# Mixture-of-experts second projection moved from plain fp32 to three-pass float32r, with split hidden activations and split second weights

A Trainium2 kernel in raw Bass, reviewed for correctness before it was run.

## The reference

~~~python
import numpy as np
import jax
import jax.numpy as jnp
def _softmax(x, axis=-1):
    return jax.nn.softmax(x, axis=axis)
def _gelu(x):
    return jax.nn.gelu(x, approximate=True)
def _silu(x):
    return jax.nn.silu(x)
def _sigmoid(x):
    return jax.nn.sigmoid(x)
def _layernorm(x, axis=-1, eps=1e-05):
    m = jnp.mean(x, axis=axis, keepdims=True)
    v = jnp.var(x, axis=axis, keepdims=True)
    return (x - m) / jnp.sqrt(v + eps)
def _scatter_add(tgt, idx, src, axis=0):
    return tgt.at[idx].add(src)
def _segment_sum(src, seg, n):
    return jax.ops.segment_sum(src, seg, n)
kernel_name = 'mk_adaln_d1_jaxref_r8_3ce4e8'
def setup_inputs(seed: int=0):
    np.random.seed(seed)
    _w = jnp.asarray
    def _L0_attn_setup():
        import jax, jax.numpy as jnp
        import numpy as np
        B, S, D = (4, 256, 128)
        H = 16
        HD = D // H
        key = jax.random.key(seed)
        ks = jax.random.split(key, 5)
        x = jax.random.normal(ks[0], (B, S, D), dtype=jnp.float32)
        w_qkv = jax.random.normal(ks[1], (3 * D, D), dtype=jnp.float32) * (1.0 / np.sqrt(D))
        b_qkv = jax.random.normal(ks[2], (3 * D,), dtype=jnp.float32) * 0.01
        w_out = jax.random.normal(ks[3], (D, D), dtype=jnp.float32) * (1.0 / np.sqrt(D))
        b_out = jax.random.normal(ks[4], (D,), dtype=jnp.float32) * 0.01
        return {'x': x, 'w_qkv': w_qkv, 'b_qkv': b_qkv, 'w_out': w_out, 'b_out': b_out}
    _L0_attn_in = _L0_attn_setup()
    def _L0_ffn_setup():
        import jax, jax.numpy as jnp
        import numpy as np
        import math
        DMODEL = 128
        DFF = 512
        NUM_EXPERTS = 8
        TOPK = 2
        CAP_FACTOR = 1.25
        EPS = 1.1920929e-07
        def _trunc_normal(key, shape, fan_in, scale=1.0):
            std = scale * (1.0 / fan_in) ** 0.5
            return jax.random.truncated_normal(key, -2.0, 2.0, shape, jnp.float32) * std
        key = jax.random.key(seed)
        ks = jax.random.split(key, 5)
        return {'x': jax.random.normal(ks[0], (2, 256, DMODEL), jnp.float32), 'router_weight': _trunc_normal(ks[1], (NUM_EXPERTS, DMODEL), DMODEL), 'ff_pre_act_weight': _trunc_normal(ks[2], (NUM_EXPERTS, DFF, DMODEL), DMODEL), 'gate_weight': _trunc_normal(ks[3], (NUM_EXPERTS, DFF, DMODEL), DMODEL), 'ff_post_act_weight': _trunc_normal(ks[4], (NUM_EXPERTS, DMODEL, DFF), DFF)}
    _L0_ffn_in = _L0_ffn_setup()
    _L0_c = _w((lambda *s: np.random.randn(*s).astype(np.float32) * 0.05)(4, 128))
    _L0_wmod = _w((lambda *s: np.random.randn(*s).astype(np.float32) * 0.05)(128, 6 * 128) * 128 ** (-0.5))
    _d = {'L0_attn_x': _L0_attn_in['x'], 'L0_attn_w_qkv': _L0_attn_in['w_qkv'], 'L0_attn_b_qkv': _L0_attn_in['b_qkv'], 'L0_attn_w_out': _L0_attn_in['w_out'], 'L0_attn_b_out': _L0_attn_in['b_out'], 'L0_ffn_router_weight': _L0_ffn_in['router_weight'], 'L0_ffn_ff_pre_act_weight': _L0_ffn_in['ff_pre_act_weight'], 'L0_ffn_gate_weight': _L0_ffn_in['gate_weight'], 'L0_ffn_ff_post_act_weight': _L0_ffn_in['ff_post_act_weight'], 'L0_c': _L0_c, 'L0_wmod': _L0_wmod}
    _x0 = _d['L0_attn_x']
    _d['L0_attn_x'] = jax.random.normal(jax.random.fold_in(jax.random.key(seed), 1), (4, 1024, 128), dtype=_x0.dtype)
    del _x0
    return _d
def reference(L0_attn_x, L0_attn_w_qkv, L0_attn_b_qkv, L0_attn_w_out, L0_attn_b_out, L0_ffn_router_weight, L0_ffn_ff_pre_act_weight, L0_ffn_gate_weight, L0_ffn_ff_post_act_weight, L0_c, L0_wmod):
    def _L0_attn_ref(x, w_qkv, b_qkv, w_out, b_out):
        import jax, jax.numpy as jnp
        import numpy as np
        B, S, D = (4, 256, 128)
        H = 16
        HD = D // H
        b, s, d = x.shape
        qkv = x @ w_qkv.T + b_qkv
        q, k, v = jnp.split(qkv, 3, axis=2)
        q = q.reshape(b, s, H, HD).transpose(0, 2, 1, 3)
        k = k.reshape(b, s, H, HD).transpose(0, 2, 1, 3)
        v = v.reshape(b, s, H, HD).transpose(0, 2, 1, 3)
        att = jnp.einsum('bhqd,bhkd->bhqk', q, k) / np.sqrt(HD)
        causal = jnp.tril(jnp.ones((s, s), dtype=bool))
        att = jnp.where(causal[None, None], att, -jnp.inf)
        att = jax.nn.softmax(att, axis=-1)
        y = jnp.einsum('bhqk,bhkd->bhqd', att, v)
        y = y.transpose(0, 2, 1, 3).reshape(b, s, d)
        return y @ w_out.T + b_out
    def _L0_ffn_ref(x, router_weight, ff_pre_act_weight, gate_weight, ff_post_act_weight):
        import jax, jax.numpy as jnp
        import numpy as np
        import math
        DMODEL = 128
        DFF = 512
        NUM_EXPERTS = 8
        TOPK = 2
        CAP_FACTOR = 1.25
        EPS = 1.1920929e-07
        def _trunc_normal(key, shape, fan_in, scale=1.0):
            std = scale * (1.0 / fan_in) ** 0.5
            return jax.random.truncated_normal(key, -2.0, 2.0, shape, jnp.float32) * std
        orig_shape = x.shape
        h = x.reshape(-1, DMODEL)
        T = h.shape[0]
        logits = jnp.einsum('th,eh->te', h, router_weight)
        probs = jax.nn.softmax(logits.astype(jnp.float32), axis=-1)
        topk_probs, selected = jax.lax.top_k(probs, TOPK)
        topk_probs = topk_probs / jnp.maximum(topk_probs.sum(-1, keepdims=True), EPS)
        flat_tokens = jnp.repeat(jnp.arange(T), TOPK)
        flat_experts = selected.reshape(-1)
        flat_weights = topk_probs.reshape(-1)
        A = T * TOPK
        capacity = max(1, math.ceil(CAP_FACTOR * A / NUM_EXPERTS))
        weight_order = jnp.argsort(-flat_weights, stable=True)
        grouped_order = jnp.argsort(flat_experts[weight_order], stable=True)
        sort_order = weight_order[grouped_order]
        se = flat_experts[sort_order]
        st = flat_tokens[sort_order]
        sw = flat_weights[sort_order]
        counts = jnp.bincount(se, length=NUM_EXPERTS)
        offsets = jnp.cumsum(counts) - counts
        slot = jnp.arange(A) - offsets[se]
        keep = slot < capacity
        sw = jnp.where(keep, sw, 0.0)
        token_wsum = jnp.zeros(T, jnp.float32).at[st].add(sw)
        kept_w = sw / jnp.maximum(token_wsum[st], EPS)
        FC = NUM_EXPERTS * capacity
        dispatch = jnp.where(keep, se * capacity + slot, FC)
        expert_inputs = jnp.zeros((FC + 1, DMODEL), x.dtype).at[dispatch].set(h[st])
        expert_inputs = expert_inputs[:FC].reshape(NUM_EXPERTS, capacity, DMODEL)
        pre = jnp.einsum('ech,edh->ecd', expert_inputs, ff_pre_act_weight)
        gate = jnp.einsum('ech,edh->ecd', expert_inputs, gate_weight)
        expert_out = jnp.einsum('ecd,ehd->ech', pre * jax.nn.silu(gate), ff_post_act_weight)
        eo_flat = jnp.concatenate([expert_out.reshape(FC, DMODEL), jnp.zeros((1, DMODEL), x.dtype)], axis=0)
        updates = eo_flat[dispatch] * kept_w.astype(x.dtype)[:, None]
        out = jnp.zeros((T, DMODEL), x.dtype).at[st].add(updates)
        return out.reshape(orig_shape)
    x = L0_attn_x
    mod = (_silu(L0_c) @ L0_wmod).reshape(L0_c.shape[0], 6, 1, -1)
    sa, ca, ga, sb, cb, gb = (mod[:, 0], mod[:, 1], mod[:, 2], mod[:, 3], mod[:, 4], mod[:, 5])
    ga = (2 * (ga >= 0) - 1) * jnp.maximum(jnp.abs(ga), 0.25)
    gb = (2 * (gb >= 0) - 1) * jnp.maximum(jnp.abs(gb), 0.25)
    h = _layernorm(x, axis=-1) * (1 + ca) + sa
    x = x + ga * _L0_attn_ref(h, L0_attn_w_qkv, L0_attn_b_qkv, L0_attn_w_out, L0_attn_b_out)
    h = _layernorm(x, axis=-1) * (1 + cb) + sb
    x = x + gb * _L0_ffn_ref(h, L0_ffn_router_weight, L0_ffn_ff_pre_act_weight, L0_ffn_gate_weight, L0_ffn_ff_post_act_weight)
    return x
_drawn_inputs = setup_inputs
def setup_inputs(seed=0):
    import zlib
    import numpy as np
    out = dict(_drawn_inputs(seed))
    spreads = {}
    factors = {'L0_attn_b_qkv': 8.0, 'L0_attn_b_out': 8.0}
    for name, (base, spread) in spreads.items():
        noise = np.random.default_rng([zlib.crc32(name.encode()), seed]).standard_normal(out[name].shape)
        drawn = base * np.exp(spread * noise) if base else spread * noise
        out[name] = jnp.asarray(drawn.astype(out[name].dtype))
    for name, factor in factors.items():
        out[name] = (out[name] * factor).astype(out[name].dtype)
    return out
~~~

## The kernel before

This version passed the check below.

Parts that the change does not touch are left out, as marked.

~~~python
from contextlib import ExitStack
import concourse.bass as bass
from concourse import mybir
ALU = mybir.AluOpType
ACT = mybir.ActivationFunctionType
F32 = mybir.dt.float32
BF16 = mybir.dt.bfloat16
F32R = mybir.dt.float32r
I32 = mybir.dt.int32
AX = mybir.AxisListType
P = 128
NB, S, D = 4, 1024, 128
H, HD = 16, 8
GH = 4
NG = H // GH
NN = NB * NG
T = NB * S
NT = T // P
BT = S // P
NE, F = 8, 512
CAP = 1280
SLOTS = NE * CAP
ST = CAP // P
FC = F // P
CH = ((0, 4), (4, 4), (8, 2))
ROW = D + 2
EPS_LN = 1e-5
EPS = 1.1920929e-07
NEG = -1e30
FAR = 1048576.0
SCALE = float(HD) ** -0.5
QUNITS = [
# ... lines 33 to 42 left out
NQU = 2 * len(QUNITS)
KUNITS = [
# ... lines 45 to 54 left out
NK = len(KUNITS)
NKU = GH * NK
NP = 3
NP2 = GH // 2
KR, KM = 48, 51
# ... lines 60 to 62 left out
MASKED = [any(diagonal(p) for p in kind) for kind in KUNITS]
NMASK = sum(MASKED)
QSTEP = [-7 + u * 32 // NQU for u in range(NQU)]
EARLY = sum(q < 0 for q in QSTEP)
NSTEP, MSTEP = 24, 29
def after(engine, semaphore, count):
    if not (isinstance(count, int) and count <= 0):
        engine.wait_ge(semaphore, count)
def build(nc, x, wqkvT, bqkv, bv, woT, bout, rT, w1T, wgT, w2T, cT, wmod, out):
    with ExitStack() as ctx:
        def sb(name, shape, dt=F32):
            return ctx.enter_context(nc.sbuf_tensor(name, shape, dt))
        def sem(name):
            return ctx.enter_context(nc.semaphore(name))
        def dram(name, shape, dt=F32):
            return nc.dram_tensor(name, shape, dt, kind="Internal").ap()
# ... lines 79 to 154 left out
        maskb = sb("maskb", [P, NE, NT], BF16)
        w_raw = [early[:, i * 3 * F:(i + 1) * 3 * F] for i in range(2)]
        attention = ExitStack()
        stack = attention.enter_context(nc.sbuf_tensor("stack", [P, 2 * NG * S], F32))
        prob_all = attention.enter_context(nc.sbuf_tensor("prob_all", [P, NP * GH * 512], F32))
# ... lines 160 to 171 left out
        def rt(by_expert=False):
            i = next(tile_no)
            v = prob_all[:, i * 256:(i + 1) * 256]
            return v.rearrange("p (e t) -> p e t", e=NE) if by_expert else v.rearrange("p (t e) -> p t e", e=NE)
        eq, wa, wb = (rt() for _ in range(3))
        wsel, cmp_, keep, rank, slot, scan1, excl = (rt(True) for _ in range(7))
        prod = rt()
        attention.close()
        w_h, w_l = ([sb(f"w_{n}{i}", [P, 2 * F], F32R) for i in range(2)] for n in "hl")
        x_h, x_l = ([sb(f"x_{n}{i}", [P, CAP], F32R) for i in range(2)] for n in "hl")
        flat_vals = vals[:].rearrange("p n t d -> p (n t d)")
        flat_ys = ys[:].rearrange("p n t d -> p (n t d)")
        NX = ST * ROW
        xr = [flat_vals[:, i * NX:(i + 1) * NX].rearrange("p (s r) -> p s r", s=ST) for i in range(2)]
        yo = [flat_ys[:, i * CAP:(i + 1) * CAP].rearrange("p (s d) -> p s d", s=ST) for i in range(2)]
        dest_of = [sb(f"dest_of{i}", [P, ST], I32) for i in range(2)]
        weight_of = [sb(f"weight_of{i}", [P, ST]) for i in range(2)]
        sg = [hT[i] for i in range(2)]
        hid = [sb(f"hid{i}", [P, FC, 512]) for i in range(2)]
        g1 = vals[:].rearrange("p n t d -> p (n t d)").rearrange("p (t d) -> p t d", d=D)
        psum = ctx.enter_context(nc.psum_tensor("psum", [P, 8, 512], F32))
        x_in = [sem(f"x_in{q}") for q in range(4)]
        w_in, wmod_in = sem("w_in"), sem("wmod_in")
        consts_ready, fill_ready, filled = sem("consts_ready"), sem("fill_ready"), sem("filled")
        exp_c, one_c, rec_c, silu_c, wide_c = (sem(n) for n in ("exp_c", "one_c", "rec_c", "silu_c", "wide_c"))
        modcol_mm, modcol_ready, modrow_mm, modrow_copied = (
            sem(n) for n in ("modcol_mm", "modcol_ready", "modrow_mm", "modrow_copied"))
        gates_ready = sem("gates_ready")
        ln_stats, ln_aggr, ln_eps, ln_rstd, ln_norm = (
            sem(n) for n in ("ln_stats", "ln_aggr", "ln_eps", "ln_rstd", "ln_norm"))
        xT_mm, hT_ready, qk_mm, v_mm = (sem(n) for n in ("xT_mm", "hT_ready", "qk_mm", "v_mm"))
        part_hi, part_res, part_mid, part_lo, v_ready = (
            sem(n) for n in ("part_hi", "part_res", "part_mid", "part_lo", "v_ready"))
        parts_out = [sem(f"parts_out{i}") for i in range(2)]
        stacks_clear, v_staged = sem("stacks_clear"), sem("v_staged")
        staged = [sem(f"staged{i}") for i in range(NG)]
        q_scores, maxed, k_scores, exped, masked = (
# ... lines 209 to 211 left out
        m_step, mT_mm, mT_copied, m_rows = (sem(n) for n in ("m_step", "mT_mm", "mT_copied", "m_rows"))
        pool_waited, act_waited, dve_waited = sem("pool_waited"), sem("act_waited"), sem("dve_waited")
        gates_folded, y_cont, yT_mm, yT_ready, proj_mm, bias_in, x1_ready = (
            sem(n) for n in ("gates_folded", "y_cont", "yT_mm", "yT_ready", "proj_mm", "bias_in", "x1_ready"))
# ... lines 216 to 218 left out
        logit_mm, logit_ready, route_step, lg_shifted, exp_l, chosen, prefix_mm, prefix_read, idx_ready, scattered = (
            sem(n) for n in ("logit_mm", "logit_ready", "route_step", "lg_shifted", "exp_l", "chosen", "prefix_mm",
                             "prefix_read", "idx_ready", "scattered"))
        last_norm = sem("last_norm")
        iotas, rev_ready, dest_ready, dest_in = (sem(n) for n in ("iotas", "rev_ready", "dest_ready", "dest_in"))
        redo_ready, last_step, redo_step, chosen_part, chosen_mm, above_part, above_mm = (
            sem(n) for n in ("redo_ready", "last_step", "redo_step", "chosen_part", "chosen_mm", "above_part",
                             "above_mm"))
        bis_step, bis_part, bis_count, redo_prefix_in, redo_prefix_mm, redo_idx, redo_rows, resent, dispatched = (
            sem(n) for n in ("bis_step", "bis_part", "bis_count", "redo_prefix_in", "redo_prefix_mm", "redo_idx",
                             "redo_rows", "resent", "dispatched"))
        rows_in = [sem(f"rows_in{i}") for i in range(2)]
        weights_in = [sem(f"weights_in{i}") for i in range(2)]
        w_high, w_low, rT_mm, x_high, x_low, dest_kept = (
            sem(n) for n in ("w_high", "w_low", "rT_mm", "x_high", "x_low", "dest_kept"))
        gate_mm = sem("gate_mm")
        up_mm, silu_ready, hid_ready, down_mm, y_ready = (
            sem(n) for n in ("up_mm", "silu_ready", "hid_ready", "down_mm", "y_ready"))
        w2_in = [sem(f"w2_in{i}") for i in range(2)]
        sent = [sem(f"sent{i}") for i in range(2)]
        res_in = [sem(f"res_in{b}") for b in range(NB)]
        gated, row_weights = (sem(n) for n in ("gated", "row_weights"))
        finished = [sem(f"finished{b}") for b in range(NB)]
        ended = sem("ended")
        block = ctx.enter_context(nc.Block())
        QB = [0, 2]
        KB = [4, 5]
        PV, MISC = 6, 7
        def masks_before(kind):
            return sum(MASKED[:kind])
        @block.sync
        def _(sp):
            sp.dma_start(ct[:], cT).then_inc(wmod_in, 16)
            sp.dma_start(wmod_s[:], wmod).then_inc(wmod_in, 16)
            def load_x(c):
                sp.dma_start(xs[:, 8 * c:8 * c + 8, :],
                             x.rearrange("b (t p) d -> p (b t) d", p=P)[:, 8 * c:8 * c + 8, :]).then_inc(x_in[c], 16)
# ... lines 256 to 309 left out
            def load_second_weights(e, q):
                sp.dma_start(w_raw[q][:, 2 * F:3 * F].rearrange("p (c d) -> p c d", c=FC),
                             w2T[bass.ds(e, 1), :, :].rearrange("e (c p) h -> p (e c) h", p=P)
                             ).then_inc(w2_in[q], 16)
            def load_rows(e, q):
                sp.dma_start(xr[q], slot_rows[bass.ds(e * CAP, CAP), :].rearrange("(s p) r -> p s r", p=P)
# ... lines 316 to 327 left out
                group(0, m, True)
            with sp.Fori(1, NB - 1) as b:
                for m in range(NG):
                    group(b, m, True)
            for m in range(NG - 1):
                group(NB - 1, m, False)
            sp.wait_ge(k_scores, NN * NKU)
            sp.wait_ge(dispatched, 1)
            for q in range(2):
                load_rows(q, q)
            with sp.Fori(0, 3) as j:
                for q in range(2):
                    e = j * 2 + q
                    sp.wait_ge(w_low, e + 1)
                    load_weights(e + 2, q)
                    sp.wait_ge(rT_mm, e * 3 + 3)
                    sp.wait_ge(dest_kept, e + 1)
                    load_rows(e + 2, q)
                    sp.wait_ge(down_mm, e * 3 + 3)
                    load_second_weights(e + 2, q)
            for q in range(2):
                sp.wait_ge(sent[q], 4 * 16 * ST)
            for b in range(NB):
                sp.dma_start(g1[:, b * BT:b * BT + BT, :],
                             sums[b * S:b * S + S, :].rearrange("(t p) d -> p t d", p=P)).then_inc(res_in[b], 16)
            for b in (0, 2, 1, 3):
                sp.wait_ge(finished[b], 1)
                sp.dma_start(out[b].rearrange("(t p) d -> p t d", p=P), g1[:, b * BT:b * BT + BT, :]
                             ).then_inc(ended, 16)
            sp.wait_ge(ended, 16 * NB)
        @block.gpsimd
        def _(pool):
            nc.gpsimd.memset(fill[:], 0.0).then_inc(fill_ready, 1)
            pool.wait_ge(fill_ready, 1)
            nc.gpsimd.memset(fill[:, D:D + 1].bitcast(I32), int(FAR)).then_inc(fill_ready, 2)
            nc.gpsimd.memset(mhalf[:], -0.5).then_inc(consts_ready, 1)
            for m in (identf, identb):
# ... lines 365 to 400 left out
            def low_parts(b):
                for half in range(2):
                    for j in range(2):
                        pool.wait_ge(part_mid, b * 4 + 2 * half + j + 1)
                        pool.sem_inc(pool_waited, 1)
                        nc.gpsimd.tensor_tensor(parts[b % 2][half][j][:, 2, :], pres[half][j], parts[b % 2][half][j][:, 1, :],
                                                ALU.subtract).then_inc(part_lo, 1)
            low_parts(0)
            for b in range(1, NB - 1):
# ... lines 410 to 439 left out
            def gather_heads(b):
                pool.wait_ge(o_norm, b * (2 * NG) + 2 * NG)
                pool.sem_inc(pool_waited, 1)
                for half in range(2):
                    nc.gpsimd.tensor_copy(
# ... lines 445 to 455 left out
            def second_norm(b, half):
# ... lines 457 to 466 left out
                pool.wait_ge(h2_step, c * 3 + 2)
                pool.sem_inc(pool_waited, 1)
                nc.gpsimd.tensor_tensor(h, h, modrow[:, bass.ds(b, 1), 2, :].to_broadcast([P, 4, D]), ALU.mult
                                        ).then_inc(h2_step, 1)
                pool.wait_ge(h2_step, c * 3 + 3)
                pool.sem_inc(pool_waited, 1)
                nc.gpsimd.tensor_tensor(h, h, modrow[:, bass.ds(b, 1), 1, :].to_broadcast([P, 4, D]), ALU.add
                                        ).then_inc(h2_ready, 1)
            def keep_rows(b, half):
                c = b * 2 + half
                h = rows[:, 0, 4 * half:4 * half + 4, 0:D]
                pool.wait_ge(h2_ready, c + 1)
                pool.sem_inc(pool_waited, 1)
                nc.gpsimd.tensor_copy(rows[:, 1, 4 * half:4 * half + 4, 0:D], h).then_inc(h2_kept, 1)
                nc.gpsimd.tensor_copy(kept_rows[:, bass.ds(c * 4, 4), :], h).then_inc(h2_kept, 1)
# ... lines 482 to 484 left out
            def scatter(b):
# ... lines 486 to 489 left out
                pool.wait_ge(filled, 32 * NG)
                pool.sem_inc(pool_waited, 1)
                for t in range(BT):
                    for k in range(2):
# ... lines 494 to 496 left out
            def group(b, m, last, mix):
                n = b * NG + m
                for kind in range(NK):
                    if MASKED[kind]:
                        pool.wait_ge(exped, n * NKU + GH * kind + GH)
                        pool.sem_inc(pool_waited, 1)
                        done = [p for p in KUNITS[kind] if diagonal(p)]
                        for piece in done:
# ... lines 505 to 509 left out
                    if kind == 2:
                        if not last:
                            after(pool, pv_done, n * NK)
                            pool.sem_inc(pool_waited, 1)
                            stage_v(n + 1, (m + 1) % 2)
                        if mix and m == 0:
# ... lines 516 to 549 left out
            def low_weights(e, q):
                pool.wait_ge(w_high, e + 1)
                pool.sem_inc(pool_waited, 1)
                nc.gpsimd.tensor_tensor(w_l[q][:], w_raw[q][:, 0:2 * F], w_h[q][:].bitcast(F32), ALU.subtract).then_inc(w_low, 1)
            for q in range(2):
                low_weights(q, q)
# ... lines 556 to 578 left out
            def send(j, q, before_it):
                e = j * 2 + q
                after(pool, sent[1 - q], (before_it + q) * (16 * ST))
                for n, (s0, ns) in enumerate(CH):
                    pool.wait_ge(y_ready, e * 3 + n + 1)
                    pool.sem_inc(pool_waited, 1)
                    for st in range(s0, s0 + ns):
                        nc.gpsimd.indirect_dma_start(
# ... lines 587 to 603 left out
        def _(pe):
# ... lines 605 to 719 left out
            def prefix_counts(b, bank):
                pe.wait_ge(chosen, b + 1)
                m = maskbb[:].rearrange("p e t -> p (e t)")
                nc.tensor.matmul(psum[:, bank, 0:64], before[:], m, start=True, stop=True)
                nc.tensor.matmul(psum[:, bank, 64:128], onesb[:], m, start=True, stop=True).then_inc(prefix_mm, 1)
            def group(b, m, first, more, mix):
                n = b * NG + m
# ... lines 727 to 832 left out
            with pe.If(again > 0):
                with pe.Fori(0, 30) as i:
                    pe.wait_ge(bis_part, i + 1)
                    nc.tensor.matmul(psum[:, 0, 0:NE], onesb[:], part8[:], start=True, stop=True).then_inc(bis_count, 1)
                pe.wait_ge(above_part, 1)
                nc.tensor.matmul(psum[:, 3, 0:NE], onesb[:], part8[:], start=True, stop=True).then_inc(above_mm, 1)
                for k in range(2):
                    pe.wait_ge(redo_prefix_in, k + 1)
                    m = maskb[:].rearrange("p e t -> p (e t)")
                    nc.tensor.matmul(psum[:, 1 + k, 0:256], before[:], m, start=True, stop=True)
                    nc.tensor.matmul(psum[:, 1 + k, 256:512], onesb[:], m, start=True, stop=True
                                     ).then_inc(redo_prefix_mm, 1)
            def turn_rows(e, q, n):
                s0, ns = CH[n]
                if n < 2:
                    after(pe, x_low, e * 3 if n == 0 else e * 3 - 1)
                else:
                    pe.wait_ge(x_low, e * 3 + 1)
                for i in range(ns):
                    mm = nc.tensor.transpose(psum[:, n % 2, i * P:i * P + P], xr[q][:, s0 + i, 0:D], identf[:])
                mm.then_inc(rT_mm, 1)
            def split_product(out_ap, left, right):
                for i, (a, b) in enumerate(((0, 0), (0, 1), (1, 0))):
                    mm = nc.tensor.matmul(out_ap, left[a], right[b], start=i == 0, stop=i == 2)
                return mm
            def up(e, q, n):
                s0, ns = CH[n]
                for f in range(FC):
                    k = (e * 3 + n) * FC + f
                    for j, read, done in ((1, silu_ready, gate_mm), (0, hid_ready, up_mm)):
                        after(pe, read, k - 1)
                        c = j * F + f * P
                        mm = split_product(psum[:, 2 + 2 * (f % 2) + j, 0:ns * P],
                                           (w_h[q][:, c:c + P], w_l[q][:, c:c + P]),
                                           tuple(x[q][:, s0 * P:(s0 + ns) * P] for x in (x_h, x_l)))
                        mm.then_inc(done, 1)
            def down(e, q, n, par):
                s0, ns = CH[n]
                pe.wait_ge(hid_ready, (e * 3 + n) * FC + FC)
                after(pe, y_ready, e * 3 + n - 1)
                for i in range(ns):
                    for f in range(FC):
                        c = 2 * F + f * D
                        mm = nc.tensor.matmul(psum[:, 6 + par, i * P:i * P + P], hid[par][:, f, i * P:i * P + P],
                                              w_raw[q][:, c:c + D], start=f == 0, stop=f == FC - 1)
                mm.then_inc(down_mm, 1)
            def expert(j, q, last):
                e = j * 2 + q
                pe.wait_ge(w_low, e + 1)
                pe.wait_ge(x_low, e * 3 + 3)
                up(e, q, 0)
                up(e, q, 1)
                pe.wait_ge(w2_in[q], j * 16 + 16)
                down(e, q, 0, q)
                up(e, q, 2)
                if not last:
                    pe.wait_ge(rows_in[1 - q], (j + q) * 16 + 16)
                    turn_rows(e + 1, 1 - q, 0)
                    turn_rows(e + 1, 1 - q, 1)
                down(e, q, 1, 1 - q)
                if not last:
                    turn_rows(e + 1, 1 - q, 2)
                down(e, q, 2, q)
            pe.wait_ge(rows_in[0], 16)
            for n in range(3):
                turn_rows(0, 0, n)
            for q in range(2):
                expert(0, q, False)
            with pe.Fori(1, NE // 2 - 1) as j:
                for q in range(2):
                    expert(j, q, False)
# ... lines 904 to 906 left out
        def _(act):
            act.wait_ge(wmod_in, 32)
            nc.scalar.activation(et[:], ct[:], ACT.Exp, scale=-1.0).then_inc(exp_c, 1)
            for b in range(NB):
                act.wait_ge(modrow_mm, b + 1)
                nc.scalar.activation(modrow[:, b, 0:2, :], psum[:, b, 0:256], ACT.Copy).then_inc(modrow_copied, 1)
                nc.scalar.activation(modrow[:, b, 2:4, :], psum[:, b, 256:512], ACT.Copy).then_inc(modrow_copied, 1)
            act.wait_ge(modcol_ready, 2)
            def modulate(b, half):
                act.wait_ge(xT_mm, b * 2 + half + 1)
                act.sem_inc(act_waited, 1)
                nc.scalar.activation(hT[half][:], psum[:, half, :], ACT.Identity,
                                     bias=modcol[:, 0, bass.ds(b, 1)], scale=modcol[:, 1, bass.ds(b, 1)]
                                     ).then_inc(hT_ready, 1)
            def high_parts(b, half):
                c = b * 2 + half
                for j in range(2):
                    act.wait_ge(qk_mm, c * 2 + j + 1)
                    if j == 0 and b >= 2:
                        act.wait_ge(parts_out[b % 2], b // 2 * 96)
                    nc.scalar.activation(parts[b % 2][half][j][:, 0, :], psum[:, 2 + 2 * j + half, :], ACT.Identity,
                                         bias=bqkv_s[:, j:j + 1]).then_inc(part_hi, 1)
            def middle_parts(b, half):
                for j in range(2):
                    act.wait_ge(part_res, b * 4 + 2 * half + j + 1)
                    nc.scalar.activation(parts[b % 2][half][j][:, 1, :], pres[half][j], ACT.Copy).then_inc(part_mid, 1)
            for half in range(2):
                modulate(0, half)
# ... lines 935 to 942 left out
            def max_copy(n):
                act.wait_ge(mT_mm, n + 1)
                if not (isinstance(n, int) and n == 0):
                    act.wait_ge(m_rows, n * 32)
                nc.scalar.activation(mT[:], psum[:, MISC, :].bitcast(BF16)[0:96, 0:P], ACT.Copy
                                     ).then_inc(mT_copied, 1)
            def out_copy(count, chunk, turned):
                act.wait_ge(pv_done, count)
                after(act, oT_mm, turned)
                nc.scalar.activation(osb[chunk][:], psum[:, PV, :], ACT.Copy).then_inc(o_copied, 1)
            def y_out(b, half, bank):
                act.wait_ge(yT_mm, b * 2 + half + 1)
                nc.scalar.activation(yT[half][:], psum[:, bank, :], ACT.Copy).then_inc(yT_ready, 1)
            def h2_out(b, half, bank):
                act.wait_ge(h2T_mm, b * 2 + half + 1)
                nc.scalar.activation(h2T[half], psum[:, bank, :], ACT.Copy).then_inc(h2T_ready, 1)
            def logits_exp(b):
                act.wait_ge(lg_shifted, b + 1)
                act.sem_inc(act_waited, 1)
                nc.scalar.activation(lg[:], lg[:], ACT.Exp).then_inc(exp_l, 1)
            def group(b, m, first, last, mix):
                n = b * NG + m
                for s in range(NKU):
                    kind, h = divmod(s, GH)
                    if h == 0:
                        if kind >= NP:
                            act.wait_ge(pv_done, n * NK + (4 if kind == 5 else kind - 2))
                        elif not first:
                            act.wait_ge(pv_done, n * NK + kind - 2)
                    act.wait_ge(k_scores, n * NKU + s + 1)
                    nc.scalar.activation(probs[kind % NP][:, h, :], psum[:, KB[s % 2], :], ACT.Exp,
                                         scale=SCALE).then_inc(exped, 1)
                    if s == 5 and not first:
                        out_copy(n * NK, 1, n * 2 - 2)
                    if s == 17:
# ... lines 978 to 984 left out
                    if mix and m == 2 and s == 20:
                        logits_exp(b - 1)
                    if s == MSTEP and not last:
                        max_copy(n + 1)
            max_copy(0)
            for m in range(NG):
                group(0, m, m == 0, False, False)
            with act.Fori(1, NB - 1) as b:
                for m in range(NG):
                    group(b, m, False, False, True)
            for m in range(NG):
                group(NB - 1, m, False, m == NG - 1, True)
            out_copy(NN * NK, 1, NN * 2 - 2)
            for half in range(2):
                y_out(NB - 1, half, half)
            def high_weights(e, q, k):
                act.wait_ge(weights_in[q], k * 32 + 32)
                act.sem_inc(act_waited, 1)
                nc.scalar.activation(w_h[q][:], w_raw[q][:, 0:2 * F], ACT.Copy).then_inc(w_high, 1)
            for q in range(2):
                high_weights(q, q, 0)
            for half in range(2):
                h2_out(NB - 1, half, 4 + half)
            logits_exp(NB - 1)
            def high_rows(e, q, n):
                s0, ns = CH[n]
                act.wait_ge(rT_mm, e * 3 + n + 1)
                nc.scalar.activation(x_h[q][:, s0 * P:(s0 + ns) * P], psum[:, n % 2, 0:ns * P], ACT.Copy
                                     ).then_inc(x_high, 1)
            def silu(e, n):
                ns = CH[n][1]
                for f in range(FC):
                    k = (e * 3 + n) * FC + f
                    after(act, hid_ready, k - 1)
                    act.wait_ge(gate_mm, k + 1)
                    nc.scalar.activation(sg[f % 2][:, 0:ns * P], psum[:, 3 + 2 * (f % 2), 0:ns * P], ACT.Silu
                                         ).then_inc(silu_ready, 1)
            def results_out(e, q, n, par):
                s0, ns = CH[n]
                act.wait_ge(down_mm, e * 3 + n + 1)
                for i in range(ns):
                    ins = nc.scalar.activation(yo[q][:, s0 + i, :], psum[:, 6 + par, i * P:i * P + P], ACT.Copy,
                                               scale=weight_of[q][:, s0 + i:s0 + i + 1])
                ins.then_inc(y_ready, 1)
            def expert(j, q, last):
                e = j * 2 + q
                silu(e, 0)
                silu(e, 1)
                after(act, sent[q], j * (16 * ST))
                act.wait_ge(dest_kept, e + 1)
                results_out(e, q, 0, q)
                silu(e, 2)
                if not last:
                    high_rows(e + 1, 1 - q, 0)
                    high_rows(e + 1, 1 - q, 1)
                results_out(e, q, 1, 1 - q)
                if not last:
                    high_rows(e + 1, 1 - q, 2)
                results_out(e, q, 2, q)
                if not (isinstance(j, int) and j == NE // 2 - 1):
                    high_weights(e + 2, q, j + 1)
            for n in range(3):
                high_rows(0, 0, n)
            for q in range(2):
                expert(0, q, False)
            with act.Fori(1, NE // 2 - 1) as j:
                for q in range(2):
                    expert(j, q, False)
            for q in range(2):
                expert(NE // 2 - 1, q, q == 1)
        @block.vector
        def _(dve):
            dve.wait_ge(exp_c, 1)
            nc.vector.tensor_scalar(et[:], et[:], 1.0, None, ALU.add).then_inc(one_c, 1)
            dve.wait_ge(one_c, 1)
            nc.vector.reciprocal(et[:], et[:]).then_inc(rec_c, 1)
            dve.wait_ge(rec_c, 1)
            nc.vector.tensor_tensor(sc[:], ct[:], et[:], ALU.mult).then_inc(silu_c, 1)
            dve.wait_ge(silu_c, 1)
            nc.vector.tensor_copy(scb[:], sc[:].unsqueeze(2).to_broadcast([P, NB, P])).then_inc(wide_c, 1)
# ... lines 1065 to 1068 left out
            def first_stats(b):
# ... lines 1070 to 1072 left out
                dve.wait_ge(ln_stats, b + 1)
                dve.sem_inc(dve_waited, 1)
                for t in range(BT):
                    ins = nc.vector.bn_aggr(mv[:, t, :], stats[:, t, :])
# ... lines 1077 to 1089 left out
            def residues(b, half):
                c = b * 2 + half
                for j in range(2):
                    after(dve, part_lo, c * 2 + j - 3)
                    dve.wait_ge(part_hi, c * 2 + j + 1)
                    nc.vector.scalar_tensor_tensor(out=pres[half][j], in0=psum[:, 2 + 2 * j + half, :],
                                                   scalar=bqkv_s[:, j:j + 1], in1=parts[b % 2][half][j][:, 0, :],
                                                   op0=ALU.add, op1=ALU.subtract).then_inc(part_res, 1)
                dve.wait_ge(v_mm, c + 1)
                nc.vector.tensor_tensor(
# ... lines 1100 to 1141 left out
            def negated_parts(n, first):
# ... lines 1143 to 1154 left out
                nc.vector.scalar_tensor_tensor(out=res, in0=top, scalar=-1.0, in1=high,
                                               op0=ALU.mult, op1=ALU.subtract).then_inc(m_step, 1)
                dve.wait_ge(m_step, k + 3)
                nc.vector.tensor_copy(mid, res).then_inc(m_step, 1)
                dve.wait_ge(m_step, k + 4)
                nc.vector.tensor_tensor(low, res, mid, ALU.subtract).then_inc(m_step, 1)
            def normed(count, n, chunk):
                dve.wait_ge(oT_mm, count)
# ... lines 1163 to 1177 left out
            def second_stats(b, half):
                c = b * 2 + half
                dve.wait_ge(x1_ready, c + 1)
                dve.sem_inc(dve_waited, 1)
                for i in range(4):
                    ins = nc.vector.bn_stats(stats2[half][:, i, :], xs[:, bass.ds(c * 4 + i, 1), :])
                ins.then_inc(n2_stats, 1)
            def second_aggregates(b, half):
                c = b * 2 + half
                dve.wait_ge(n2_stats, c + 1)
                dve.sem_inc(dve_waited, 1)
                for i in range(4):
                    ins = nc.vector.bn_aggr(mv2[half][:, i, :], stats2[half][:, i, :])
# ... lines 1191 to 1194 left out
            STEPS = 33
# ... lines 1196 to 1204 left out
            def shifted_logits(b, bank):
# ... lines 1206 to 1210 left out
                then(b, nc.vector.tensor_reduce(m1b, lg[:], AX.X, ALU.max))
                nc.vector.tensor_tensor(lg[:], lg[:], te(m1b), ALU.subtract).then_inc(lg_shifted, 1)
            def first_choice(b):
                dve.wait_ge(exp_l, b + 1)
# ... lines 1215 to 1370 left out
            with dve.If(again > 0):
# ... lines 1372 to 1420 left out
                again_then(nc.vector.tensor_scalar(slot, rank, FAR, None, ALU.add))
                for k, (oh, sl, kp) in enumerate(((oh1[:], slot1, keep1), (oh2[:], slot2, keep2))):
                    again_then(nc.vector.tensor_tensor(prod, oh, perm(slot), ALU.mult))
                    again_then(nc.vector.tensor_reduce(sl, prod, AX.X, ALU.add))
# ... lines 1425 to 1427 left out
                nc.vector.tensor_tensor(kw1, w1s, keep1, ALU.mult)
                again_then(nc.vector.tensor_tensor(kw2, w2s, keep2, ALU.mult))
                again_then(nc.vector.tensor_tensor(sm, kw1, kw2, ALU.add))
                again_then(nc.vector.tensor_scalar(sm, sm, EPS, None, ALU.max))
                again_then(nc.vector.reciprocal(sm, sm))
                nc.vector.tensor_tensor(kw1, kw1, sm, ALU.mult)
                again_then(nc.vector.tensor_tensor(kw2, kw2, sm, ALU.mult))
                nc.vector.memset(need[:], 0.0).then_inc(redo_idx, 1)
            def low_rows(e, q, n):
                s0, ns = CH[n]
                cols = slice(s0 * P, (s0 + ns) * P)
                dve.wait_ge(x_high, e * 3 + n + 1)
                nc.vector.tensor_tensor(x_l[q][:, cols], psum[:, n % 2, 0:ns * P], x_h[q][:, cols].bitcast(F32),
                                        ALU.subtract).then_inc(x_low, 1)
            def keep_dests(e, q, j):
                dve.wait_ge(rows_in[q], j * 16 + 16)
                after(dve, sent[q], j * (16 * ST))
                nc.vector.tensor_copy(weight_of[q][:].unsqueeze(2), xr[q][:, :, D + 1:ROW])
                nc.vector.tensor_tensor(dest_of[q][:].unsqueeze(2), xr[q][:, :, D:D + 1].bitcast(I32),
                                        spare[:].unsqueeze(2), ALU.min).then_inc(dest_kept, 1)
            def hidden(e, n, par):
                ns = CH[n][1]
                after(dve, down_mm, e * 3 + n - 1)
                for f in range(FC):
                    dve.wait_ge(silu_ready, (e * 3 + n) * FC + f + 1)
                    dve.wait_ge(up_mm, (e * 3 + n) * FC + f + 1)
                    nc.vector.tensor_tensor(hid[par][:, f, 0:ns * P], psum[:, 2 + 2 * (f % 2), 0:ns * P],
                                            sg[f % 2][:, 0:ns * P], ALU.mult).then_inc(hid_ready, 1)
            def expert(j, q, last):
                e = j * 2 + q
                hidden(e, 0, q)
                hidden(e, 1, 1 - q)
                hidden(e, 2, q)
                if not last:
                    low_rows(e + 1, 1 - q, 0)
                    low_rows(e + 1, 1 - q, 1)
                    low_rows(e + 1, 1 - q, 2)
                    keep_dests(e + 1, 1 - q, j + q)
            for n in range(3):
                low_rows(0, 0, n)
            keep_dests(0, 0, 0)
            for q in range(2):
                expert(0, q, False)
            with dve.Fori(1, NE // 2 - 1) as j:
                for q in range(2):
                    expert(j, q, False)
            for q in range(2):
                expert(NE // 2 - 1, q, q == 1)
            def gate(b):
                dve.wait_ge(res_in[b], 16)
                v = g1[:, b * BT:b * BT + BT, :]
                nc.vector.tensor_tensor(v, v, modrow[:, b:b + 1, 3, :].to_broadcast([P, BT, D]), ALU.mult
                                        ).then_inc(gated, 1)
            for b in range(3):
                gate(b)
            for b in (2, 3):
                if b == 3:
                    gate(b)
                dve.wait_ge(gated, b + 1)
                v = g1[:, b * BT:b * BT + BT, :]
                nc.vector.tensor_tensor(v, v, xs[:, b * BT:b * BT + BT, :], ALU.add).then_inc(finished[b], 1)
def kernel(L0_attn_x, L0_attn_w_qkv, L0_attn_b_qkv, L0_attn_w_out, L0_attn_b_out, L0_ffn_router_weight,
# ... lines 1490 to 1513 left out
    args = {n: nc.dram_tensor(n, a.shape, mybir.dt.from_np(a.dtype), kind="ExternalInput").ap()
            for n, a in arrays.items()}
    args["out"] = nc.dram_tensor("out", [NB, S, D], F32, kind="ExternalOutput").ap()
# ... lines 1517 to 1519 left out
~~~

## The change

The down projection of each expert now uses the high/low float32r scheme that the gate and up projections already use. ScalarE rounds the hidden activations and the second weights to float32r high parts, and VectorE subtracts to get the low parts. TensorE then sums three products per 128-row block. The raw hidden tile shrinks to two rotating 512-column buffers, and the second-weight buffer is released for reload once its split is done rather than after the last matmul.

~~~diff
--- before.py
+++ after.py
@@ -186,9 +186,11 @@
         yo = [flat_ys[:, i * CAP:(i + 1) * CAP].rearrange("p (s d) -> p s d", s=ST) for i in range(2)]
         dest_of = [sb(f"dest_of{i}", [P, ST], I32) for i in range(2)]
         weight_of = [sb(f"weight_of{i}", [P, ST]) for i in range(2)]
         sg = [hT[i] for i in range(2)]
-        hid = [sb(f"hid{i}", [P, FC, 512]) for i in range(2)]
+        hid = [sb(f"hid{i}", [P, 512]) for i in range(2)]
+        hid_h, hid_l = ([sb(f"hid_{n}{i}", [P, FC, 512], F32R) for i in range(2)] for n in "hl")
+        w2_h, w2_l = ([sb(f"w2_{n}{i}", [P, FC * D], F32R) for i in range(2)] for n in "hl")
         g1 = vals[:].rearrange("p n t d -> p (n t d)").rearrange("p (t d) -> p t d", d=D)
         psum = ctx.enter_context(nc.psum_tensor("psum", [P, 8, 512], F32))
         x_in = [sem(f"x_in{q}") for q in range(4)]
         w_in, wmod_in = sem("w_in"), sem("wmod_in")
@@ -233,8 +235,9 @@
             sem(n) for n in ("w_high", "w_low", "rT_mm", "x_high", "x_low", "dest_kept"))
         gate_mm = sem("gate_mm")
         up_mm, silu_ready, hid_ready, down_mm, y_ready = (
             sem(n) for n in ("up_mm", "silu_ready", "hid_ready", "down_mm", "y_ready"))
+        hid_high, hid_low, w2_high, w2_low = (sem(n) for n in ("hid_high", "hid_low", "w2_high", "w2_low"))
         w2_in = [sem(f"w2_in{i}") for i in range(2)]
         sent = [sem(f"sent{i}") for i in range(2)]
         res_in = [sem(f"res_in{b}") for b in range(NB)]
         gated, row_weights = (sem(n) for n in ("gated", "row_weights"))
@@ -342,9 +345,9 @@
                     load_weights(e + 2, q)
                     sp.wait_ge(rT_mm, e * 3 + 3)
                     sp.wait_ge(dest_kept, e + 1)
                     load_rows(e + 2, q)
-                    sp.wait_ge(down_mm, e * 3 + 3)
+                    sp.wait_ge(w2_low, e + 1)
                     load_second_weights(e + 2, q)
             for q in range(2):
                 sp.wait_ge(sent[q], 4 * 16 * ST)
             for b in range(NB):
@@ -867,23 +870,25 @@
                                            tuple(x[q][:, s0 * P:(s0 + ns) * P] for x in (x_h, x_l)))
                         mm.then_inc(done, 1)
             def down(e, q, n, par):
                 s0, ns = CH[n]
-                pe.wait_ge(hid_ready, (e * 3 + n) * FC + FC)
+                pe.wait_ge(hid_low, (e * 3 + n) * FC + FC)
                 after(pe, y_ready, e * 3 + n - 1)
+                hids, w2s = (hid_h[par], hid_l[par]), (w2_h[q], w2_l[q])
                 for i in range(ns):
                     for f in range(FC):
-                        c = 2 * F + f * D
-                        mm = nc.tensor.matmul(psum[:, 6 + par, i * P:i * P + P], hid[par][:, f, i * P:i * P + P],
-                                              w_raw[q][:, c:c + D], start=f == 0, stop=f == FC - 1)
+                        for k, (a, c) in enumerate(((0, 0), (0, 1), (1, 0))):
+                            mm = nc.tensor.matmul(psum[:, 6 + par, i * P:i * P + P],
+                                                  hids[a][:, f, i * P:i * P + P], w2s[c][:, f * D:f * D + D],
+                                                  start=f == 0 and k == 0, stop=f == FC - 1 and k == 2)
                 mm.then_inc(down_mm, 1)
             def expert(j, q, last):
                 e = j * 2 + q
                 pe.wait_ge(w_low, e + 1)
                 pe.wait_ge(x_low, e * 3 + 3)
                 up(e, q, 0)
                 up(e, q, 1)
-                pe.wait_ge(w2_in[q], j * 16 + 16)
+                pe.wait_ge(w2_low, e + 1)
                 down(e, q, 0, q)
                 up(e, q, 2)
                 if not last:
                     pe.wait_ge(rows_in[1 - q], (j + q) * 16 + 16)
@@ -1000,26 +1005,41 @@
             def high_weights(e, q, k):
                 act.wait_ge(weights_in[q], k * 32 + 32)
                 act.sem_inc(act_waited, 1)
                 nc.scalar.activation(w_h[q][:], w_raw[q][:, 0:2 * F], ACT.Copy).then_inc(w_high, 1)
+            def high_second(e, q, k):
+                act.wait_ge(w2_in[q], k * 16 + 16)
+                act.sem_inc(act_waited, 1)
+                nc.scalar.activation(w2_h[q][:], w_raw[q][:, 2 * F:3 * F], ACT.Copy).then_inc(w2_high, 1)
             for q in range(2):
                 high_weights(q, q, 0)
+                high_second(q, q, 0)
             for half in range(2):
                 h2_out(NB - 1, half, 4 + half)
             logits_exp(NB - 1)
             def high_rows(e, q, n):
                 s0, ns = CH[n]
                 act.wait_ge(rT_mm, e * 3 + n + 1)
                 nc.scalar.activation(x_h[q][:, s0 * P:(s0 + ns) * P], psum[:, n % 2, 0:ns * P], ACT.Copy
                                      ).then_inc(x_high, 1)
-            def silu(e, n):
+            def high_hidden(e, n, f, par):
+                ns = CH[n][1]
+                act.wait_ge(hid_ready, (e * 3 + n) * FC + f + 1)
+                if f == 0:
+                    after(act, down_mm, e * 3 + n - 1)
+                nc.scalar.activation(hid_h[par][:, f, 0:ns * P], hid[f % 2][:, 0:ns * P], ACT.Copy
+                                     ).then_inc(hid_high, 1)
+            def silu(e, n, par):
                 ns = CH[n][1]
                 for f in range(FC):
                     k = (e * 3 + n) * FC + f
                     after(act, hid_ready, k - 1)
                     act.wait_ge(gate_mm, k + 1)
                     nc.scalar.activation(sg[f % 2][:, 0:ns * P], psum[:, 3 + 2 * (f % 2), 0:ns * P], ACT.Silu
                                          ).then_inc(silu_ready, 1)
+                    if f:
+                        high_hidden(e, n, f - 1, par)
+                high_hidden(e, n, FC - 1, par)
             def results_out(e, q, n, par):
                 s0, ns = CH[n]
                 act.wait_ge(down_mm, e * 3 + n + 1)
                 for i in range(ns):
@@ -1027,14 +1047,14 @@
                                                scale=weight_of[q][:, s0 + i:s0 + i + 1])
                 ins.then_inc(y_ready, 1)
             def expert(j, q, last):
                 e = j * 2 + q
-                silu(e, 0)
-                silu(e, 1)
+                silu(e, 0, q)
+                silu(e, 1, 1 - q)
                 after(act, sent[q], j * (16 * ST))
                 act.wait_ge(dest_kept, e + 1)
                 results_out(e, q, 0, q)
-                silu(e, 2)
+                silu(e, 2, q)
                 if not last:
                     high_rows(e + 1, 1 - q, 0)
                     high_rows(e + 1, 1 - q, 1)
                 results_out(e, q, 1, 1 - q)
@@ -1042,8 +1062,9 @@
                     high_rows(e + 1, 1 - q, 2)
                 results_out(e, q, 2, q)
                 if not (isinstance(j, int) and j == NE // 2 - 1):
                     high_weights(e + 2, q, j + 1)
+                    high_second(e + 2, q, j + 1)
             for n in range(3):
                 high_rows(0, 0, n)
             for q in range(2):
                 expert(0, q, False)
@@ -1444,16 +1465,28 @@
                 after(dve, sent[q], j * (16 * ST))
                 nc.vector.tensor_copy(weight_of[q][:].unsqueeze(2), xr[q][:, :, D + 1:ROW])
                 nc.vector.tensor_tensor(dest_of[q][:].unsqueeze(2), xr[q][:, :, D:D + 1].bitcast(I32),
                                         spare[:].unsqueeze(2), ALU.min).then_inc(dest_kept, 1)
+            def low_hidden(e, n, f, par):
+                ns = CH[n][1]
+                dve.wait_ge(hid_high, (e * 3 + n) * FC + f + 1)
+                nc.vector.tensor_tensor(hid_l[par][:, f, 0:ns * P], hid[f % 2][:, 0:ns * P],
+                                        hid_h[par][:, f, 0:ns * P].bitcast(F32), ALU.subtract).then_inc(hid_low, 1)
+            def low_second(e, q):
+                dve.wait_ge(w2_high, e + 1)
+                dve.sem_inc(dve_waited, 1)
+                nc.vector.tensor_tensor(w2_l[q][:], w_raw[q][:, 2 * F:3 * F], w2_h[q][:].bitcast(F32), ALU.subtract
+                                        ).then_inc(w2_low, 1)
             def hidden(e, n, par):
                 ns = CH[n][1]
-                after(dve, down_mm, e * 3 + n - 1)
                 for f in range(FC):
                     dve.wait_ge(silu_ready, (e * 3 + n) * FC + f + 1)
                     dve.wait_ge(up_mm, (e * 3 + n) * FC + f + 1)
-                    nc.vector.tensor_tensor(hid[par][:, f, 0:ns * P], psum[:, 2 + 2 * (f % 2), 0:ns * P],
+                    nc.vector.tensor_tensor(hid[f % 2][:, 0:ns * P], psum[:, 2 + 2 * (f % 2), 0:ns * P],
                                             sg[f % 2][:, 0:ns * P], ALU.mult).then_inc(hid_ready, 1)
+                    if f:
+                        low_hidden(e, n, f - 1, par)
+                low_hidden(e, n, FC - 1, par)
             def expert(j, q, last):
                 e = j * 2 + q
                 hidden(e, 0, q)
                 hidden(e, 1, 1 - q)
@@ -1462,11 +1495,16 @@
                     low_rows(e + 1, 1 - q, 0)
                     low_rows(e + 1, 1 - q, 1)
                     low_rows(e + 1, 1 - q, 2)
                     keep_dests(e + 1, 1 - q, j + q)
+                if not (isinstance(j, int) and j == NE // 2 - 1):
+                    dve.wait_ge(down_mm, e * 3 + 3)
+                    low_second(e + 2, q)
             for n in range(3):
                 low_rows(0, 0, n)
             keep_dests(0, 0, 0)
+            for q in range(2):
+                low_second(q, q)
             for q in range(2):
                 expert(0, q, False)
             with dve.Fori(1, NE // 2 - 1) as j:
                 for q in range(2):
~~~

## The check

The check is the build for the chip, then a run in the instruction-level simulator with its race detector on. The run must end, and the outputs must be finite and agree with the reference within bounds. The ways it can end:

A. it passes
B. a data race: two accesses to the same memory (SBUF, PSUM or DRAM) that nothing orders, a PSUM bank conflict among them
C. a semaphore race: a wait that different increments can meet, or an increment or clear that is not ordered with a wait and can change what the wait sees
D. deadlock or hang: instructions wait on each other for ever, whether the build finds the cycle, the simulator stops, or the run times out
E. NaN or inf turns up in an output or on the way
F. wrong values: finite, but they differ from the reference by more than the check allows
G. a read of memory that was never written or still holds another tile's data, or an access out of bounds
H. the build refuses the kernel: no space, an operand or instruction that the hardware rules do not allow, or a check of the builder such as low-precision accumulation
I. the chip stops the program with an error

## The review, before the run

**Raw `hid[f % 2]`.** VectorE writes it; ScalarE `high_hidden` and VectorE `low_hidden` read it. VectorE's order is mult 0, mult 1, low 0, mult 2, low 1, mult 3, low 2, low 3. Mult 2 overwrites slot 0 after low 0, which waited on `hid_high` for f=0, so ScalarE's read is over. low 0 and mult 2 themselves are ordered only by the in-order VectorE queue, a write after a read. The read in `low_hidden` of VectorE's own write is covered through `hid_ready` → ScalarE → `hid_high`. Across chunks, low 2 and low 3 precede the next f=0 and f=1.

**`hid_h[par]`, `hid_l[par]`.** With c = 3e+n, `par` runs 0,1,0 for e=0 and 1,0,1 for e=1, so it alternates with c. Reuse needs the down product of c-2 finished, which is `down_mm` ≥ c-1; `after(act, down_mm, e * 3 + n - 1)` is exactly that. VectorE's write of `hid_l` follows through `hid_high`. PE waits for `hid_low` = 4c+4, which implies all the high parts. The existing `x_h`/`x_low` pair relies on the same transitive order.

**`w2_h`, `w2_l`, `w_raw[..2F:3F]`.** SP reloads after `w2_low` ≥ e+1, which follows both readers of the raw weights. ScalarE rewrites `w2_h[q]` after `results_out(e, q, 2)` has waited for `down_mm` ≥ 3e+3. VectorE waits for the same count explicitly before `low_second(e + 2, q)`. PE waits for `w2_low` ≥ e+1.

**Counts.** `w2_high` and `w2_low` get 2 initial increments plus 6 from j=0..2, 8 in all. PE needs up to 8 and SP up to 6. `w2_in[q]` is awaited at 16, 32, 48, 64 against four loads. The next load is issued only after the previous wait has passed, so no wait can be met by the wrong DMA. `hid_high`, `hid_low` and `hid_ready` each have one producer engine.

**Deadlock.**
- ScalarE runs silu 0, silu 1, high 0, silu 2, and so on. high 0 needs mult 0; mult 1 needs silu 1; silu 2 needs mult 0. There is no cycle.
- For n=2, ScalarE needs down(e,0), which PE issues before up(e,2); `results_out(e,0)` already waits for it.
- VectorE's wait at the end of an expert comes after `low_rows` and `keep_dests` for e+1. PE can therefore finish down(e,2), and ScalarE can reach `high_second`.
- The early `high_second(q, q, 0)` needs the first second-weight loads. None appears in SP's visible code after the attention groups, so they should lie in the omitted earlier part.

**Overlay on freed attention memory.** Assuming stack allocation, offsets from the attention base are `stack` 0–32 KiB and `prob_all` 32–56 KiB. The new `hid_h` sits at about 40–56 KiB, over routing tiles, but is written only after `hid_ready`, which follows VectorE's routing. `w2_h`, written early by ScalarE, starts near 72 KiB, beyond `prob_all`.

**PSUM and numerics.** `start` fires once per 128-column group, and each group finishes before the next clears the bank's written bits. Banks 6 and 7 keep the `y_ready` guard. Dropping only low×low is ample precision, and this product comes after routing. Every column that is read has been written.

**Least trust: SBUF space.** The expert region was 16 (`w_h`/`w_l`) + 20 (`x_h`/`x_l`) + 16 (`hid`) = 52 KiB, under the 56 KiB attention region. It is now 16 + 20 + 4 + 32 + 8 = 80 KiB, so the peak rises by about 24 KiB. The Trainium skill's SBUF page gives about 208 KiB usable per partition, so everything allocated earlier must stay under about 128 KiB. The visible large tensors (`xs`, `vals`, `ys`, `kept_rows`, `rows`, `modrow`, the parts buffers) could approach that, and the heavy aliasing hints at pressure. Cutting `hid` to 512 columns suggests the space was budgeted. The omitted declarations prevent a proof.

Chances: A 0.54, B 0.07, C 0.02, D 0.03, E 0.01, F 0.02, G 0.02, H 0.28, I 0.01.

Forecast: A

## The result

The version failed with a data race.

~~~text
RaceCondition: Single-core race (core 0)
WRITE(hid0) without proper synchronization with prior op READ(hid0) which is DVE instruction #934, but this WRITE is only synchronized with DVE instructions through #932.
Prior Instruction I-11973 : DVE TensorTensor wait:S[hid_high]>=1 out=[dt.float32r@hid_l0_set:[[2048, 128], [1, 512]]] in=[dt.float32@hid0_set:[[512, 128], [1, 512]], dt.float32@hid_h0_set:[[2048, 128], [1, 512]]] op=AluOpType.subtract  update:S[hid_low]++1
Current Instruction I-11976 : DVE TensorTensor wait:S[up_mm]>=3 out=[dt.float32@hid0_set:[[512, 128], [1, 512]]] in=[dt.float32@psum_set+1024:[[4096, 128], [1, 512]], dt.float32@hT0_set:[[512, 128], [1, 512]]] op=AluOpType.mult  update:S[hid_ready]++1
~~~

## The repair

A later version passed the same check. Against the failing version:

~~~diff
--- before.py
+++ after.py
@@ -1475,18 +1475,19 @@
                 dve.wait_ge(w2_high, e + 1)
                 dve.sem_inc(dve_waited, 1)
                 nc.vector.tensor_tensor(w2_l[q][:], w_raw[q][:, 2 * F:3 * F], w2_h[q][:].bitcast(F32), ALU.subtract
                                         ).then_inc(w2_low, 1)
             def hidden(e, n, par):
                 ns = CH[n][1]
                 for f in range(FC):
                     dve.wait_ge(silu_ready, (e * 3 + n) * FC + f + 1)
                     dve.wait_ge(up_mm, (e * 3 + n) * FC + f + 1)
+                    after(dve, hid_low, (e * 3 + n) * FC + f - 1)
                     nc.vector.tensor_tensor(hid[f % 2][:, 0:ns * P], psum[:, 2 + 2 * (f % 2), 0:ns * P],
                                             sg[f % 2][:, 0:ns * P], ALU.mult).then_inc(hid_ready, 1)
                     if f:
                         low_hidden(e, n, f - 1, par)
                 low_hidden(e, n, FC - 1, par)
             def expert(j, q, last):
                 e = j * 2 + q
                 hidden(e, 0, q)
                 hidden(e, 1, 1 - q)
~~~

## Why

The fault is a write after a read on one engine, over a slot that rotates every second block. Inside `hidden`, VectorE multiplies into `hid[f % 2]`. One step later it reads that slot in `low_hidden(e, n, f - 1, par)`. Two blocks on it writes the slot again. No semaphore orders that second write after the read.

VectorE's program order in one chunk is mult 0, mult 1, low 0, mult 2, low 1, mult 3, low 2, low 3. The prior instruction in the message waits for `hid_high` ≥ 1. From `(e * 3 + n) * FC + f + 1`, that is low 0 of e=0, n=0. The current instruction waits for `up_mm` ≥ 3, which is mult 2 of the same chunk. Both use `hid0`.

Now follow what mult 2 has waited for.
- It waits for `silu_ready` ≥ 3. ScalarE's third silu has k=2, and `after(act, hid_ready, k - 1)` asks for `hid_ready` ≥ 1, which is mult 0. The `high_hidden` just before it, for f=0, also asks only for `hid_ready` ≥ 1.
- It waits for `up_mm` ≥ 3. PE's third up product waits for `hid_ready` ≥ 1 through `after(pe, read, k - 1)`, which is again mult 0.

So every path back to VectorE ends at mult 0. This fits the message: with mult 0 as #932, mult 1 is #933 and low 0 is #934. The write is synchronised through #932 and misses the read at #934. Low 0 increments `hid_low`, but in this version only PE waits on that semaphore, at 4c+4 for chunk c = 3e+n. That wait does not lead back to mult 2.

By the same reading, the hole recurs for mult 3 over low 1, and, between chunks of one expert, for the next chunk's mult 0 and mult 1 over low 2 and low 3. From one expert to the next it is closed: PE waits for `hid_low` in `down(e, q, 2, q)` before it issues the next expert's up products. The detector stopped at the first pair, so no run shows the others.

Before the change, `hid[par]` was read only by PE, and `after(dve, down_mm, e * 3 + n - 1)` held VectorE back until PE was done. The change added a VectorE reader and shortened the life of the slot. It moved that wait to ScalarE's `high_hidden`, where it guards `hid_h`, and put no wait on the new VectorE reader in its place.

The repair is the single line `after(dve, hid_low, (e * 3 + n) * FC + f - 1)` before the multiply. For f=2 of chunk c it asks for `hid_low` ≥ 4c+1, which is low 0. For f=3 it asks for 4c+2, which is low 1. For f=0 it asks for 4c-1, the previous chunk's low 2, and for f=1 it asks for 4c, the previous chunk's low 3. In the first chunk f=0 and f=1 give -1 and 0, which `after` skips. Each wait names the last reader of the slot about to be written. That reader stands earlier in VectorE's own order, so no cycle arises.

The line supplies an ordering that was absent; it does not hide the report. Whether the waits for f=0 and f=1 are needed on their own was not run.

The repaired version keeps the rest of the change and passed. The float32r split of the second weights, the three-pass sums, the earlier reload after `w2_low`, the reuse of `hid_h` and `hid_l`, and the SBUF space therefore have nothing to do with the failure. What stays open is whether any value came out wrong in the failing run, since only the ordering was reported.

## On a chip

Not settled: the Trainium skill's VectorE page describes a streaming engine whose pipe empties before the next op starts, but adds that a next op that is not held starts earlier. By that page's model this multiply is not held, since the operands of both instructions cover 128 partitions and so start in the same quadrant. The missing-wait hazard it reports as measured is a read after a write, whereas this is a write after a read, and nothing shown measures that case. No wrong value was reported, so the failure rests on the checker's demand for a semaphore.

## The review in hindsight

The review found the exact pair and then dropped it: "low 0 and mult 2 themselves are ordered only by the in-order VectorE queue, a write after a read." It took queue order as sufficient for the race detector without checking that, and left B at 0.07.

The code itself hints against that assumption. GpSimd waits on its own semaphore between two writes of one buffer: `nc.gpsimd.memset(fill[:], 0.0).then_inc(fill_ready, 1)` and then `pool.wait_ge(fill_ready, 1)`. VectorE waits on itself too, for reads after its own writes, with `dve.wait_ge(one_c, 1)` and with `m_step`. These waits are for earlier writes, not for an earlier read, but they show a kernel that does not lean on engine order alone there. Asking which of VectorE's increments in this chunk mult 2 had waited for, through any chain, gives `hid_ready` ≥ 1 and nothing from `hid_low`, which is the tool's report.

The review applied the chain test properly elsewhere. It closed `hid_l` through `down_mm` → ScalarE → `hid_high`, and the read of VectorE's own write through `hid_ready` → ScalarE → `hid_high`. The raw `hid` slot was the one place where it accepted engine order instead of a chain.

Its largest doubt, 0.28 on H for SBUF space, was not borne out. The failing version reached the race detector, and the repaired version passed with the same buffers.

## What to carry to other kernels

When a change makes a buffer's producer engine also one of its readers, with compute instructions on VectorE, ScalarE or GpSimd, look for the semaphore wait or explicit drain that orders that engine's next write after its own read; this race detector does not accept the engine's queue order in its place. For a rotating slot, count which increment each reader of that slot makes, and check that the next writer waits for that number, directly or through a chain of semaphores, across chunk boundaries too. When a wait on an old reader is removed, list the new readers and check what orders the next write after each one.
